# A change to a kernel

A Trainium2 kernel in raw Bass. Each change is traced through the code before it is run; then its result is given, and at the end why.

## The inputs

From the reference program:

~~~python
kernel_name = 'mk_audio_tower_d1_tok_audfeat512_r4_c4c472'
~~~

The reference program's inputs, by name, type and shape:

~~~text
x: float32 [32, 125, 23]
L0_tok_W: float32 [128, 115]
L0_tok_b: float32 [128]
L0_tok_gamma: float32 [128]
L0_tok_beta: float32 [128]
L0_attn_edge_index: int32 [2, 8192]
L0_attn_edge_attr: float32 [8192, 3]
L0_attn_q_w: float32 [128, 128]
L0_attn_q_b: float32 [128]
L0_attn_k_w: float32 [128, 128]
L0_attn_k_b: float32 [128]
L0_attn_v_w: float32 [128, 128]
L0_attn_v_b: float32 [128]
L0_attn_o_w: float32 [128, 128]
L0_attn_o_b: float32 [128]
L0_attn_eb_w: float32 [8, 3]
L0_attn_eb_b: float32 [8]
L0_ffn_Wr: float32 [128, 8]
L0_ffn_br: float32 [8]
L0_ffn_W1: float32 [8, 128, 512]
L0_ffn_b1: float32 [8, 512]
L0_ffn_W2: float32 [8, 512, 128]
L0_ffn_b2: float32 [8, 128]
~~~

## The kernel

This version passes the check below. Parts that the changes do not touch are left out, as marked.

~~~python
from contextlib import ExitStack
import numpy as np
import concourse.bass as bass
from concourse import mybir
F32 = mybir.dt.float32
BF16 = mybir.dt.bfloat16
I32 = mybir.dt.int32
ALU = mybir.AluOpType
ACT = mybir.ActivationFunctionType
AX = mybir.AxisListType
EPS = 1e-5
B, TF, DI = 32, 125, 23
CTX = 5
L = TF - CTX + 1
N = B * L
D = 128
H, HD = 8, 16
HB = 32
HG = 4
SEG = (L - 1) // 4
RUN = (SEG + CTX) * DI
CH = 4 * L
NCH = N // CH
PL = 2 * L
NP = B // 2
NEDGE = 8192
EF = NEDGE // 128
EG = 8
E, F = 8, 512
FC = F // 128
NT = (N + E * 127) // 128
RING = 12
NOROW = 8192
CAP = 4352
EARLY = 5
WX = E + D + 1
ROW = 2 * D + 2
GROUPS = tuple((b, 4) for b in range(0, B, 4))
NG = len(GROUPS)
# ... lines 40 to 42 left out
def build(nc, x, tok_W, tok_b, gamma, beta, edge_index, edge_attr, q_w, q_b, k_w, k_b, v_w, v_b, o_w, o_b,
          eb_w, eb_b, Wr, br, W1, b1, W2, b2, out):
    with ExitStack() as ctx:
        def sb(name, shape, dt=F32):
            return ctx.enter_context(nc.sbuf_tensor(name, shape, dt))
        def sem(name):
            return ctx.enter_context(nc.semaphore(name))
        region_d = nc.dram_tensor("region_d", [E * CAP, ROW], F32, kind="Internal").ap()
        psS = ctx.enter_context(nc.psum_tensor("psS", [128, 4, 512], F32))
        psO = ctx.enter_context(nc.psum_tensor("psO", [128, 512], F32))
        psU = ctx.enter_context(nc.psum_tensor("psU", [128, 512], F32))
        psB = ctx.enter_context(nc.psum_tensor("psB", [128, 2, 512], F32))
# ... lines 55 to 57 left out
        before = sb("before", [128, 128], BF16)
# ... lines 59 to 67 left out
        ones_e = sb("ones_e", [128, E])
        pads = sb("pads", [128, ROW])
        col_iota = sb("col_iota", [128, EF * EG])
        minus_half = sb("minus_half", [128, 2])
# ... lines 72 to 129 left out
        V = sb("V", [128, 2, 2, H, HB])
        nmax = sb("nmax", [128, 128])
        PT = sb("PT", [128, 2, HG, 2, L])
# ... lines 133 to 138 left out
        rs2 = sb("rs2", [128, 8])
        rows = sb("rows", [128, B, E + ROW])
        lg = sb("lg", [128, 8, E])
        top = sb("top", [128, 2, 4])
# ... lines 143 to 146 left out
        picked_row = sb("picked_row", [128, 4, E])
        pos = sb("pos", [128, B], I32)
        early_n = sb("early_n", [128, E], I32)
        early_f = sb("early_f", [128, 2, E])
        early_to = sb("early_to", [128, E + 1])
        early_t = sb("early_t", [128, E + 1])
        early_skip = sb("early_skip", [128, E])
        next_row = sb("next_row", [128, E])
        slot_row = sb("slot_row", [128, 1])
        early_past = sb("early_past", [1, 2, NT1, E])
        early_at = sb("early_at", [1, NT1])
        all_t = sb("all_t", [128, E], I32)
        rest_t = sb("rest_t", [128, 2, E])
        base_e = sb("base_e", [128, E])
        lim = sb("lim", [128, 2, E])
        skip = sb("skip", [128, E])
        past = sb("past", [128, 3, E])
        slot = sb("slot", [128, 5])
        place = sb("place", [128, 3])
        eid = sb("eid", [1, NT], I32)
        row0 = sb("row0", [1, NT], I32)
        again = sb("again", [128, NT2], BF16)
        part0 = sb("part0", [128, 1])
        mask = sb("mask", [128, NT], I32)
        sidx = sb("sidx", [128, NT], I32)
        xg = sb("xg", [128, RING, ROW])
        xgT = sb("xgT", [128, 2, 128])
        W1_tile = sb("W1_tile", [128, 2, F])
        hT = sb("hT", [128, 2, F])
        resid = sb("resid", [128, RING, D])
        y_out = sb("y_out", [128, RING, D])
        l_x, l_tokW, l_proj, l_edges, l_cols, l_rows, l_ffn, l_attr, l_qkb, l_wr = map(
            sem, "l_x l_tokW l_proj l_edges l_cols l_rows l_ffn l_attr l_qkb l_wr".split())
        s_power, s_colio, s_seen = sem("s_power"), sem("s_colio"), sem("s_seen")
        a_keyT, a_1h, a_bits = sem("a_keyT"), sem("a_1h"), sem("a_bits")
        s_const, s_ident = sem("s_const"), sem("s_ident")
        s_rowset = sem("s_rowset")
        a_wt, a_w4, a_xt, a_y, a_bias = map(sem, "a_wt a_w4 a_xt a_y a_bias".split())
        a_wts, a_pat, a_relu, a_bst = map(sem, "a_wts a_pat a_relu a_bst".split())
        a_var, a_rstd, a_pool, a_ac = map(sem, "a_var a_rstd a_pool a_ac".split())
        a_chain, a_keyed, a_biasT, a_lasti, a_bpad, a_addk, a_vbm, a_vbo, a_ob, a_cen, a_wrc, a_owp, a_owx = map(
            sem, "a_chain a_keyed a_biasT a_lasti a_bpad a_addk a_vbm a_vbo a_ob a_cen a_wrc a_owp a_owx".split())
        s_S, s_nT, s_ST, s_PV, s_bT, s_OT, s_P = map(sem, "s_S s_nT s_ST s_PV s_bT s_OT s_P".split())
        s_h0, s_xn_T, s_k, s_q, s_V = map(sem, "s_h0 s_xn_T s_k s_q s_V".split())
        s_max, s_rd, s_on, s_qm, s_h1, s_sq2, s_x2 = map(sem, "s_max s_rd s_on s_qm s_h1 s_sq2 s_x2".split())
        s_kT, s_Vs, s_lg, s_sq1 = map(sem, "s_kT s_Vs s_lg s_sq1".split())
        s_exp, s_OTs, s_oT, s_h0T, s_h0k, s_xT, s_qs = map(sem, "s_exp s_OTs s_oT s_h0T s_h0k s_xT s_qs".split())
        s_v1, s_r1, s_xn, s_h0b, s_v2, s_r2 = map(sem, "s_v1 s_r1 s_xn s_h0b s_v2 s_r2".split())
        s_top = sem("s_top")
        r_oh, r_sum, r_seen, r_rank, r_pick, r_pos, r_cnt, r_chain, r_eid, r_row, r_again, r_mask, f_si = map(
            sem, "r_oh r_sum r_seen r_rank r_pick r_pos r_cnt r_chain r_eid r_row r_again r_mask f_si".split())
        d_early, d_rows, d_pads = sem("d_early"), sem("d_rows"), sem("d_pads")
        r_cnt1, r_slots = sem("r_cnt1"), sem("r_slots")
        s_pads, s_rowid = sem("s_pads"), sem("s_rowid")
        f_ld = [sem(f"f_ld{u}") for u in range(RING)]
        f_sca = [sem(f"f_sca{u}") for u in range(RING)]
        f_Xt, f_xT, f_L1, f_hA, f_hV, f_L2, f_rs, f_y = map(
            sem, "f_Xt f_xT f_L1 f_hA f_hV f_L2 f_rs f_y".split())
        f_b1, f_b1T, f_w1 = sem("f_b1"), sem("f_b1T"), sem("f_w1")
        N_CONST = 18
        PATCH_BANK = (3, 4, 5, 6, 7, 0, 3, 4)
        N_COLS, N_ROWS = 5, 4
        STEPS = B + 5
        def ranked(g):
            b0, nb = GROUPS[g]
            return b0 + nb + (5 if b0 + nb <= B - 8 else 6 if b0 + nb < B else 4)
        COUNT = ranked(EARLY - 1) + 1
        ALONG = STEPS - B
        def scatter_step(b):
            g = next(n for n, (b0, nb) in enumerate(GROUPS) if b0 <= b < b0 + nb)
            first, i = ranked(g) + 1, b - GROUPS[g][0]
            return first + (i if first < B else i // 2)
        def has(t, back, n=B):
            return 0 <= t - back < n
        def tile_out(s):
            return psB[:, 1, 0:D] if s < NT1 else (psO if s % 2 == 0 else psU)[:, 128:128 + D]
        def score_half(turned):
            return psS[0:L, :, turned * 256:turned * 256 + 256].rearrange("p j (a n) -> p j a n", a=2)[:, :, :, 0:L]
        block = ctx.enter_context(nc.Block())
        @block.sync
        def _(sp):
            sp.dma_start(edge_i[:, :, :], edge_index.rearrange("a (f p) -> f a p", p=128)).then_inc(l_edges, 16)
            sp.dma_start(tokW_sb[:, :], tok_W).then_inc(l_tokW, 16)
            for n, w in enumerate((q_w, k_w, v_w, o_w)):
                sp.dma_start(proj_in[:, n, :], w).then_inc(l_proj, 16)
            sp.dma_start(Wr_sb[:, :], Wr).then_inc(l_wr, 16)
            for n, v in enumerate((tok_b, gamma, beta, v_b, o_b)):
                sp.dma_start(col3[:, n:n + 1], v.rearrange("(p a) -> p a", a=1)).then_inc(l_cols, 16)
            sp.wait_ge(s_rowset, 4)
            for n, v in enumerate((q_b, k_b)):
                sp.dma_start(qk_row[0:1, n, :].rearrange("p (h c) -> p h c", c=HB)[:, :, 0:HD],
                             v.rearrange("(a h c) -> a h c", a=1, c=HD)).then_inc(l_qkb, 16)
            for t, v in ((br_bc, br), (ebb_bc, eb_b)):
                sp.dma_start(t[:, :], v.partition_broadcast(128)).then_inc(l_rows, 16)
            sp.dma_start(ebw_bc[:, :], eb_w.rearrange("h k -> (h k)").partition_broadcast(128)).then_inc(l_rows, 16)
            sp.dma_start(b2_bc[:, :], b2.rearrange("e d -> (e d)").partition_broadcast(128)).then_inc(l_rows, 16)
            sp.wait_ge(l_attr, 16)
            sp.dma_start(W1_sb[:, :].rearrange("d (e f) -> d e f", e=E), W1.rearrange("e d f -> d e f")).then_inc(l_ffn, 16)
            sp.dma_start(W2_sb[:, :].rearrange("h (g o) -> h g o", o=D),
                         W2.rearrange("e (c h) o -> h (e c) o", h=128)).then_inc(l_ffn, 16)
            sp.dma_start(b1_in[:, :], b1.rearrange("e (c h) -> (e c) h", h=128)).then_inc(l_ffn, 16)
            sp.wait_ge(s_pads, 2)
            sp.dma_start(region_d[0:E * CAP, :].rearrange("(e r) c -> r e c", r=CAP)[0:128, :, :],
                         pads[:, :].unsqueeze(1).to_broadcast([128, E, ROW])).then_inc(d_pads, 16)
            def first_row(s):
                return sp.value_load(row0[0:1, s:s + 1], min_val=0, max_val=E * CAP - 128)
            def load_rows(s, first):
                u = s % RING
                if s >= RING:
                    sp.wait_ge(f_sca[u], 16 * (s // RING))
                sp.dma_start(xg[:, u, :], region_d[bass.ds(first, 128), :]).then_inc(f_ld[u], 16)
            sp.wait_ge(r_row, 1)
            first = first_row(0)
# ... lines 260 to 268 left out
            for s in range(NT1 + 1, NT):
                load_rows(s, first_row(s))
            for u in range(RING):
                sp.wait_ge(f_sca[u], 16 * len(range(u, NT, RING)))
        @block.gpsimd
        def _(pool):
            pool.memset(ident[:, :], 0.0).then_inc(s_ident, 1)
            pool.wait_ge(s_ident, 1)
            pool.affine_select(out=ident[:, :], in_=ident[:, :], compare_op=ALU.not_equal, fill=1.0, base=0,
                               pattern=[[-1, 128]], channel_multiplier=1).then_inc(s_ident, 1)
            pool.memset(qk_row[:, :, :], 0.0).then_inc(s_rowset, 1)
            pool.wait_ge(s_rowset, 1)
            pool.memset(qk_row[:, 0, :].rearrange("p (h c) -> p h c", c=HB)[:, :, HD:HD + 1], 4.0).then_inc(s_rowset, 1)
            for g in range(2):
                pool.memset(qk_row[:, 1, g * 128:(g + 1) * 128].rearrange("p (h c) -> p h c", c=HB)[:, :, HD + 1 + g:HD + 2 + g],
                            1.0).then_inc(s_rowset, 1)
            pool.memset(before[:, :], 1.0).then_inc(s_const, 1)
            pool.memset(ones_bf[:, :], 1.0).then_inc(s_const, 1)
            pool.memset(ones_e[:, :], 1.0).then_inc(s_const, 1)
            pool.memset(minus_half[:, :], -0.5).then_inc(s_const, 1)
            pool.memset(qwT[:, :], 0.0).then_inc(s_const, 1)
            pool.memset(kwT[:, :], 0.0).then_inc(s_const, 1)
            pool.memset(bias_pad[:, :], 0.0).then_inc(s_const, 1)
            pool.memset(V[:, :, :, :, HD + 1:HB], 0.0).then_inc(s_const, 1)
            pool.memset(V[:, :, :, :, HD:HD + 1], 1.0).then_inc(s_const, 1)
            pool.memset(idX[:, E + D:WX], 1.0 / D).then_inc(s_const, 1)
            pool.memset(nmax[:, :], 0.0).then_inc(s_const, 1)
            fl = dict(allow_small_or_imprecise_dtypes=True)
            pool.iota(slot_iota[:, :], pattern=[[1, 128]], base=0, channel_multiplier=0, **fl).then_inc(s_const, 1)
            pool.iota(tile_iota[:, :], pattern=[[1, NT1]], base=0, channel_multiplier=0, **fl).then_inc(s_const, 1)
            pool.iota(tile_rows[:, :], pattern=[[128, NT1]], base=0, channel_multiplier=0, **fl).then_inc(s_const, 1)
            pool.iota(rank8[:, :], pattern=[[-1, E]], base=E, channel_multiplier=0, **fl).then_inc(s_const, 1)
            pool.iota(expert_iota[:, :], pattern=[[1, E]], base=0, channel_multiplier=0, **fl).then_inc(s_const, 1)
            pool.iota(power[:, 0, :], pattern=[[-128 // EG, EG]], base=127, channel_multiplier=1, **fl).then_inc(s_const, 1)
            pool.wait_ge(s_const, 17)
            pool.affine_select(out=before[:, :], in_=before[:, :], compare_op=ALU.is_ge, fill=0.0, base=-1,
                               pattern=[[1, 128]], channel_multiplier=-1).then_inc(s_const, 1)
            pool.affine_select(out=power[:, 0, :], in_=power[:, 0, :], compare_op=ALU.is_ge, fill=0.0, base=0,
                               pattern=[[-128 // EG, EG]], channel_multiplier=1).then_inc(s_power, 1)
            pool.wait_ge(s_power, 1)
            pool.affine_select(out=power[:, 0, :], in_=power[:, 0, :], compare_op=ALU.is_ge, fill=0.0, base=128 // EG - 1,
                               pattern=[[128 // EG, EG]], channel_multiplier=-1).then_inc(s_power, 1)
            pool.iota(col_iota[:, :], pattern=[[1, EF * EG]], base=1, channel_multiplier=0, **fl).then_inc(s_colio, 1)
            pool.iota(part0[:, :], pattern=[[0, 1]], base=0, channel_multiplier=1, **fl).then_inc(s_colio, 1)
            pool.iota(seen[:, :, :], pattern=[[0, NG + 1], [CAP, E]], base=0, channel_multiplier=0, **fl).then_inc(s_seen, 1)
            pool.wait_ge(s_seen, 1)
            pool.affine_select(out=seen[:, :, :], in_=seen[:, :, :], compare_op=ALU.is_ge, fill=0.0, base=-L,
                               pattern=[[0, NG + 1], [0, E]], channel_multiplier=1).then_inc(s_seen, 1)
            pool.iota(base_e[:, :], pattern=[[CAP, E]], base=0, channel_multiplier=0, **fl).then_inc(s_colio, 1)
            pool.iota(part_rows[:, :], pattern=[[0, 1]], base=0, channel_multiplier=128, **fl).then_inc(s_colio, 1)
            pool.memset(early_to[:, 0:1], 0.0).then_inc(s_colio, 1)
            pool.memset(early_t[:, E:E + 1], 0.0).then_inc(s_colio, 1)
            pool.memset(mask[:, 0:NT1], 0).then_inc(s_colio, 1)
            pool.memset(pads[:, 0:ROW - 1], 0.0).then_inc(s_pads, 1)
            pool.iota(pads[:, ROW - 1:ROW].bitcast(I32), pattern=[[0, 1]], base=NOROW, channel_multiplier=0).then_inc(s_pads, 1)
            pool.iota(rows[0:L, :, E + ROW - 1:E + ROW].bitcast(I32).rearrange("p b a -> p (b a)"), pattern=[[L, B]], base=0,
                      channel_multiplier=1).then_inc(s_rowid, 1)
            pool.wait_ge(a_var, 1)
            pool.tensor_scalar(bn_r[:, 0:1], bn_mv[:, 1:2], 1.0, EPS, ALU.mult, ALU.add).then_inc(a_pool, 1)
            pool.wait_ge(a_pool, 1)
            pool.tensor_tensor(bn_r[:, 1:2], bn_r[:, 0:1], minus_half[:, 0:1], ALU.pow).then_inc(a_rstd, 1)
            pool.wait_ge(a_lasti, 1)
            pool.indirect_dma_start(attr[0:L, :], None, edge_attr, bass.IndirectOffsetOnAxis(last_i[0:L, 0:1], 0),
                                    bounds_check=NEDGE - 1, oob_is_err=False).then_inc(l_attr, 16)
            def norm1(p):
                pool.wait_ge(s_sq1, 2 * p + 2)
                pool.tensor_scalar(var1[0:L, :], ss1[0:L, :], 1.0 / D, EPS, ALU.mult, ALU.add).then_inc(s_v1, 1)
                if p > 0:
                    pool.wait_ge(s_xn, 2 * p)
                pool.wait_ge(s_v1, p + 1)
                pool.tensor_tensor(rs1[0:L, :], var1[0:L, :], minus_half[0:L, :], ALU.pow).then_inc(s_r1, 1)
                if p > 0:
                    pool.wait_ge(s_xn_T, p)
                pool.wait_ge(s_r1, p + 1)
                pool.tensor_scalar(xn[0:L, 0, :], h0k[0:L, p % 2, 0, E:E + D], rs1[0:L, 0:1], 0.0, ALU.mult, ALU.add).then_inc(s_xn, 1)
                pool.tensor_scalar(xn[0:L, 1, :], h0k[0:L, p % 2, 1, E:E + D], rs1[0:L, 1:2], 0.0, ALU.mult, ALU.add).then_inc(s_xn, 1)
            def biased_rows(p):
                pool.wait_ge(a_ob, 1)
                pool.tensor_tensor(rows[0:L, 2 * p:2 * p + 2, 0:WX], h0k[0:L, p % 2, :, :],
                                   ob_bc[0:L, :].unsqueeze(1).to_broadcast([L, 2, WX]), ALU.add).then_inc(s_h0b, 1)
            def logits(g):
                b0, nb = GROUPS[g]
                v = b0 % 8
                if g > 1:
                    pool.wait_ge(s_top, 4 * g - 6)
                pool.wait_ge(s_r2, b0 + nb)
                pool.tensor_tensor(lg[0:L, v:v + nb, :], rows[0:L, b0:b0 + nb, 0:E],
                                   rs2[0:L, v:v + nb].unsqueeze(2).to_broadcast([L, nb, E]), ALU.mult).then_inc(s_lg, 1)
                pool.wait_ge(s_lg, 2 * g + 1)
                pool.tensor_tensor(lg[0:L, v:v + nb, :], lg[0:L, v:v + nb, :],
                                   br_bc[0:L, :].unsqueeze(1).to_broadcast([L, nb, E]), ALU.add).then_inc(s_lg, 1)
            def rstd2(b):
                c = slice(b % 4, b % 4 + 1)
                pool.wait_ge(s_sq2, b + 1)
                pool.tensor_scalar(var2[0:L, c], ss2[0:L, c], 1.0 / D, EPS, ALU.mult, ALU.add).then_inc(s_v2, 1)
                pool.wait_ge(s_v2, b + 1)
                if b >= 8:
                    pool.wait_ge(s_x2, b - 7)
                pool.tensor_tensor(rs2[0:L, b % 8:b % 8 + 1], var2[0:L, c], minus_half[0:L, 0:1], ALU.pow).then_inc(s_r2, 1)
                for g in range(NG):
                    if GROUPS[g][0] + GROUPS[g][1] == b + 1:
                        logits(g)
            def scatter_rows(b):
                g = next(n for n, (b0, nb) in enumerate(GROUPS) if b0 <= b < b0 + nb)
                pool.wait_ge(r_pos, g + 1)
                pool.wait_ge(s_x2, b + 1)
                pool.indirect_dma_start(region_d, bass.IndirectOffsetOnAxis(pos[0:L, b:b + 1], 0), rows[0:L, b, E:E + ROW], None,
                                        bounds_check=E * CAP - 1, oob_is_err=False).then_inc(d_early if b < B1 else d_rows, 16)
            def scatter_out(s):
                u = s % RING
                pool.wait_ge(f_si, s + 1)
                pool.wait_ge(f_y, s + 1)
                pool.indirect_dma_start(out, bass.IndirectOffsetOnAxis(sidx[:, s:s + 1], 0), y_out[:, u, :], None,
                                        bounds_check=N - 1, oob_is_err=False).then_inc(f_sca[u], 16)
            pool.wait_ge(s_rowid, 1)
            pool.wait_ge(l_rows, 16 * N_ROWS)
            for q in range(3):
                norm1(q)
                biased_rows(q)
            done = 0
            for t in range(B):
                p = t // 2
                if t == 8:
                    pool.wait_ge(d_pads, 16)
                if t % 2 == 1 and t > 1 and p + 2 < NP:
                    biased_rows(p + 2)
                if has(t, 4) and t >= B - 1:
                    rstd2(t - 4)
                while done < B and scatter_step(done) <= t and done <= t - 8:
                    scatter_rows(done)
                    done += 1
                if t % 2 == 0 and t > 0 and p + 2 < NP:
                    norm1(p + 2)
                if has(t, 4) and t < B - 1:
                    rstd2(t - 4)
            for t in range(B, STEPS):
                if t == B + 3:
                    for b in range(done, B - 6):
                        scatter_rows(b)
                    done = B - 6
                if has(t, 4):
                    rstd2(t - 4)
                while done < B and scatter_step(done) <= t:
                    scatter_rows(done)
                    done += 1
            for b in range(done, B):
                scatter_rows(b)
            for s in range(NT):
                scatter_out(s)
        @block.scalar
        def _(act):
            act.dma_start(xs[:, :], bass.AP(x.tensor, 0, [[TF * DI, B], [SEG * DI, 4], [1, RUN]])).then_inc(l_x, 16)
            for t in range(8):
                act.wait_ge(a_xt, t + 1)
                bank = banks[PATCH_BANK[t]]
                ni = min(4, SEG - 4 * t)
                dst = patT[0:CTX * DI, :].rearrange("p (b l) -> p b l", l=L)[:, :, 0:4 * SEG] \
                    .rearrange("p b (j i) -> p i b j", i=SEG)[:, 4 * t:4 * t + ni]
                src = bank[0:CTX * DI, 0:128 * ni].rearrange("p (i b j) -> p i b j", i=ni, j=4)
                act.activation(dst, src, ACT.Identity).then_inc(a_pat, 1)
# ... lines 429 to 447 left out
            def batch_norm(p):
                if p > 0:
                    act.wait_ge(s_h0, p)
                act.activation(h0T[:, :], yT[:, p * PL:(p + 1) * PL], ACT.Identity, bias=bn_ac[:, 1:2],
                               scale=bn_ac[:, 0:1]).then_inc(s_h0T, 1)
            def h0_copy(p, bank):
                act.wait_ge(s_h0, p + 1)
                if p > 1:
                    act.wait_ge(s_h0b, p - 1)
                act.activation(h0k[0:L, p % 2, :, :], bank[0:L, 0:2 * WX].rearrange("p (k d) -> p k d", k=2),
                               ACT.Identity).then_inc(s_h0k, 1)
            def xT_copy(p, bank):
                act.wait_ge(s_xn_T, p + 1)
                if p >= 2:
                    act.wait_ge(s_V, p - 1)
                act.activation(xT[:, p % 2, :], bank[:, 0:PL], ACT.Identity).then_inc(s_xT, 1)
            def q_copy(p, bank):
                act.wait_ge(s_q, p + 1)
                for g in range(2):
                    act.activation(qT[:, p % 2, g, :], bank[:, g * PL:(g + 1) * PL], ACT.Identity,
                                   bias=qk_col[:, g:g + 1], scale=0.25).then_inc(s_qs, 1)
            def v_copy(p, bank):
                act.wait_ge(s_V, p + 1)
                if p >= 2:
                    act.wait_ge(s_PV, 2 * p - 2)
                act.activation(V[0:L, p % 2, :, :, 0:HD], bank[0:L, 0:2 * D].rearrange("p (k h c) -> p k h c", k=2, c=HD),
                               ACT.Identity).then_inc(s_Vs, 1)
            tile_expert = [None, None]
            def W1_copy(s):
                e = act.value_load(eid[0:1, s:s + 1], min_val=0, max_val=E - 1)
                if s >= 2:
                    act.wait_ge(f_L1, s - 1)
                act.activation(W1_tile[:, s % 2, :], W1_sb[:, bass.ds(e * F, F)], ACT.Identity).then_inc(f_w1, 1)
                tile_expert[s % 2] = e
            def xgT_copy(s):
                act.wait_ge(f_Xt, s + 1)
                if s >= 2:
                    act.wait_ge(f_L1, s - 1)
                act.activation(xgT[:, s % 2, :], psB[:, 0, 0:128], ACT.Identity).then_inc(f_xT, 1)
            def relu(s):
                e = tile_expert[s % 2]
                act.wait_ge(f_L1, s + 1)
                if s >= 2:
                    act.wait_ge(f_L2, s - 1)
                for c in range(FC // 2):
                    ins = act.activation(hT[:, s % 2, c * 128:(c + 1) * 128], psS[:, s % 2, c * 128:(c + 1) * 128], ACT.Relu,
                                         bias=b1T[:, bass.ds(e * FC + c, 1)])
                ins.then_inc(f_hA, 1)
            def ffn_tile(s, end):
                if s + 1 < end:
                    W1_copy(s + 1)
                    xgT_copy(s + 1)
                relu(s)
# ... lines 501 to 514 left out
            def turned_copy(b):
                act.wait_ge(s_OT, b + 1)
                act.activation(oT[:, :], psO[:, 256:256 + L], ACT.Identity).then_inc(s_oT, 1)
            def exponent(b):
                act.wait_ge(s_ST, b + 1)
                if b + 1 < B:
                    act.wait_ge(s_max, b + 2)
                if b >= 2:
                    act.wait_ge(s_PV, b - 1)
                act.activation(PT[0:L, b % 2, :, :, :], score_half(1), ACT.Exp).then_inc(s_exp, 1)
            def sums_copy(b):
                act.wait_ge(s_PV, b + 1)
                act.activation(OTs[:, :, :], psO[:, 0:256].rearrange("p (a n) -> p a n", a=2)[:, :, 0:L],
                               ACT.Identity).then_inc(s_OTs, 1)
            def scaled_rows(b):
                act.wait_ge(s_r2, b + 1)
                act.activation(rows[0:L, b, WX:WX + D], rows[0:L, b, E:E + D], ACT.Identity,
                               scale=rs2[0:L, b % 8:b % 8 + 1]).then_inc(s_x2, 1)
            for t in range(B):
# ... lines 534 to 590 left out
        def _(dve):
            links = [0]
            def link(ins, chain=a_chain, count=links):
                count[0] += 1
                ins.then_inc(chain, 1)
                dve.wait_ge(chain, count[0])
            dve.wait_ge(s_ident, 2)
            dve.tensor_scalar(idX[:, E:E + D], ident[:, :], -1.0 / D, None, ALU.add).then_inc(a_cen, 1)
            dve.wait_ge(l_edges, 16)
            link(dve.tensor_copy(edge_f[:, :, :], edge_i[:, :, :]))
# ... lines 601 to 607 left out
            link(dve.tensor_copy(power[:, 1, :].bitcast(I32), power[:, 0, :]))
            link(dve.tensor_scalar(power[:, 2, :].bitcast(I32), power[:, 1, :].bitcast(I32), 23, None, ALU.logical_shift_left))
            dve.tensor_copy(power_bf[:, :], power[:, 2, :]).then_inc(s_power, 1)
            dve.wait_ge(a_wt, 1)
# ... lines 612 to 629 left out
            dve.wait_ge(a_bits, 8)
            dve.wait_ge(s_colio, 1)
            link(dve.scalar_tensor_tensor(out=col_hit[0:L, :], in0=bits, scalar=0.0, in1=col_iota[0:L, :],
                                          op0=ALU.is_gt, op1=ALU.mult))
# ... lines 634 to 639 left out
            link(dve.scalar_tensor_tensor(out=picked[0:L, :], in0=col_iota[0:L, :], scalar=found[0:L, 0:1], in1=bits,
                                          op0=ALU.is_equal, op1=ALU.mult, accum_out=found[0:L, 1:2]))
            link(dve.tensor_scalar(found[0:L, 2:3].bitcast(I32), found[0:L, 1:2].bitcast(I32), 23, None,
                                   ALU.arith_shift_right))
            link(dve.tensor_copy(last[0:L, 0:1], found[0:L, 2:3].bitcast(I32)))
            link(dve.scalar_tensor_tensor(out=last[0:L, 0:1], in0=found[0:L, 0:1], scalar=float(128 // EG),
                                          in1=last[0:L, 0:1], op0=ALU.mult, op1=ALU.add))
            link(dve.tensor_scalar(last[0:L, 1:2], found[0:L, 0:1], 0.0, None, ALU.is_gt))
            dve.tensor_scalar(last_i[0:L, :], last[0:L, 0:1], -127.0 - 128 // EG, 0.0, ALU.add, ALU.max).then_inc(a_lasti, 1)
            dve.wait_ge(a_owp, 1)
            dve.tensor_copy(owX[:, :], banks[4][:, 0:WX]).then_inc(a_owx, 1)
            def squares1(p):
                dve.wait_ge(s_h0k, p + 1)
                if p > 0:
                    dve.wait_ge(s_v1, p)
                    dve.wait_ge(s_sq1, 2 * p)
                for k in range(2):
                    dve.scalar_tensor_tensor(out=sq1[0:L, k, :], in0=h0k[0:L, p % 2, k, E:E + D], scalar=1.0, in1=h0k[0:L, p % 2, k, E:E + D],
                                             op0=ALU.mult, op1=ALU.mult, accum_out=ss1[0:L, k:k + 1]).then_inc(s_sq1, 1)
# ... lines 659 to 667 left out
            dve.tensor_scalar(bias_pad[0:L, :].rearrange("p (h c) -> p h c", c=HB)[:, :, HD], ebias[0:L, :],
                              last[0:L, 1:2], None, ALU.mult).then_inc(a_bpad, 1)
            dve.wait_ge(a_biasT, 1)
            dve.wait_ge(a_wts, 7)
            for g in range(2):
                ins = dve.tensor_scalar(addK[:, g, :], banks[5][:, g * 128:g * 128 + L], qk_col[:, 2 + g:3 + g], None, ALU.add)
            ins.then_inc(a_addk, 1)
            dve.wait_ge(a_addk, 1)
            def k_copy(p):
                dve.wait_ge(s_k, p + 1)
                if p >= 2:
                    dve.wait_ge(s_ST, 2 * p - 2)
                dve.tensor_tensor(kT[:, p % 2, :, :].rearrange("p g (k m) -> p g k m", m=L),
                                  psB[:, 0, 0:2 * PL].rearrange("p (g k m) -> p g k m", g=2, m=L),
                                  addK[:, :, :].unsqueeze(2).to_broadcast([128, 2, 2, L]), ALU.add).then_inc(s_kT, 1)
            def expert_max(g):
                b0, nb = GROUPS[g]
                v = b0 % 8
                dve.wait_ge(s_lg, 2 * g + 2)
                dve.tensor_reduce(top[0:L, 0, 0:nb], lg[0:L, v:v + nb, :], AX.X, ALU.max).then_inc(s_top, 1)
                dve.wait_ge(s_top, 4 * g + 1)
                dve.tensor_tensor(eq[0:L, 0, 0:nb, :], lg[0:L, v:v + nb, :],
                                  top[0:L, 0, 0:nb].unsqueeze(2).to_broadcast([L, nb, E]), ALU.is_equal).then_inc(s_top, 1)
            def expert_rank(g):
                b0, nb = GROUPS[g]
                dve.wait_ge(s_top, 4 * g + 2)
                dve.tensor_tensor(eq[0:L, 1, 0:nb, :], eq[0:L, 0, 0:nb, :],
                                  rank8[0:L, :].unsqueeze(1).to_broadcast([L, nb, E]), ALU.mult).then_inc(s_top, 1)
                dve.wait_ge(s_top, 4 * g + 3)
                dve.tensor_reduce(top[0:L, 1, 0:nb], eq[0:L, 1, 0:nb, :], AX.X, ALU.max).then_inc(s_top, 1)
            def expert_onehot(g):
                b0, nb = GROUPS[g]
                dve.wait_ge(s_top, 4 * g + 4)
                dve.tensor_tensor(oh_bf[0:L, b0:b0 + nb, :], rank8[0:L, :].unsqueeze(1).to_broadcast([L, nb, E]),
                                  top[0:L, 1, 0:nb].unsqueeze(2).to_broadcast([L, nb, E]), ALU.is_equal).then_inc(r_oh, 1)
            def expert_seen(g):
                b0, nb = GROUPS[g]
                dve.wait_ge(r_oh, g + 1)
                with nc.allow_low_precision("whole numbers up to 32"):
                    dve.tensor_reduce(oh_sum[0:L, :], oh_bf[0:L, b0:b0 + nb, :].rearrange("p b e -> p e b"), AX.X,
                                      ALU.add).then_inc(r_sum, 1)
                dve.wait_ge(r_sum, g + 1)
                dve.tensor_tensor(seen[0:L, g + 1, :], seen[0:L, g, :], oh_sum[0:L, :], ALU.add).then_inc(r_seen, 1)
            def rows_picked(g):
                b0, nb = GROUPS[g]
                dve.wait_ge(r_rank, g + 1)
                dve.tensor_tensor(picked_row[0:L, 0:nb, :], psO[0:L, 384:384 + nb * E].rearrange("p (b e) -> p b e", e=E),
                                  oh_bf[0:L, b0:b0 + nb, :], ALU.mult).then_inc(r_pick, 1)
            def row_places(g):
                b0, nb = GROUPS[g]
                dve.wait_ge(r_pick, g + 1)
                with nc.allow_low_precision("whole numbers"):
                    dve.tensor_reduce(pos[0:L, b0:b0 + nb], picked_row[0:L, 0:nb, :], AX.X, ALU.add).then_inc(r_pos, 1)
            rl = [0]
            def rlink(ins):
                link(ins, r_chain, rl)
            def early_tiles():
                rlink(dve.tensor_scalar(early_n[:, :], early_n[:, :], 7, None, ALU.logical_shift_right))
                rlink(dve.tensor_copy(early_f[:, 0, :], early_n[:, :]))
                rlink(dve.tensor_tensor_scan(early_f[:, 1, :], ones_e[:, :], early_f[:, 0, :], 0.0, ALU.mult, ALU.add))
                rlink(dve.tensor_scalar(early_to[:, 1:E + 1], early_f[:, 1, :], float(NT1), None, ALU.min))
                rlink(dve.tensor_tensor(early_t[:, 0:E], early_to[:, 1:E + 1], early_to[:, 0:E], ALU.subtract))
            def early_experts():
                rlink(dve.tensor_scalar(early_skip[:, :], early_t[:, 0:E], -128.0, float(CAP), ALU.mult, ALU.add))
                rlink(dve.tensor_scalar(next_row[:, :], early_t[:, 1:E + 1], 128.0, float(CAP), ALU.mult, ALU.add))
                rlink(dve.scalar_tensor_tensor(out=slot_row[:, :], in0=early_t[:, 0:1], scalar=128.0, in1=part_rows[:, :],
                                               op0=ALU.mult, op1=ALU.add))
                rlink(dve.tensor_tensor(early_past[0:1, 0, :, :], early_to[0:1, 1:E + 1].unsqueeze(1).to_broadcast([1, NT1, E]),
                                        tile_iota[0:1, :].unsqueeze(2).to_broadcast([1, NT1, E]), ALU.is_le))
            def early_rows():
                with nc.allow_low_precision("whole numbers"):
                    dve.tensor_reduce(eid[0:1, 0:NT1], early_past[0:1, 0, :, :], AX.X, ALU.add).then_inc(r_eid, 1)
                rlink(dve.tensor_tensor(early_past[0:1, 1, :, :], early_past[0:1, 0, :, :],
                                        early_skip[0:1, :].unsqueeze(1).to_broadcast([1, NT1, E]), ALU.mult))
                rlink(dve.tensor_reduce(early_at[0:1, :], early_past[0:1, 1, :, :], AX.X, ALU.add))
                dve.tensor_tensor(row0[0:1, 0:NT1], early_at[0:1, :], tile_rows[0:1, :], ALU.add).then_inc(r_row, 1)
            def finish_rows(s):
                u = s % RING
                if s >= RING:
                    dve.wait_ge(f_sca[u], 16 * (s // RING))
                dve.wait_ge(f_L2, s + 1)
                dve.wait_ge(f_rs, s + 1)
                dve.tensor_tensor(y_out[:, u, :], tile_out(s), resid[:, u, :], ALU.add).then_inc(f_y, 1)
            def tile_expert(s):
                return dve.value_load(eid[0:1, s:s + 1], min_val=0, max_val=E - 1)
            def ffn_relu(s, e):
                dve.wait_ge(f_L1, s + 1)
                if s >= 2:
                    dve.wait_ge(f_L2, s - 1)
                for c in range(FC // 2, FC):
                    ins = dve.tensor_scalar(hT[:, s % 2, c * 128:(c + 1) * 128], psS[:, 2 + s % 2, c % 2 * 128:(c % 2 + 1) * 128],
                                            b1T[:, bass.ds(e * FC + c, 1)], 0.0, ALU.add, ALU.max)
                ins.then_inc(f_hV, 1)
            def ffn_resid(s, e):
                u = s % RING
                dve.wait_ge(f_ld[u], 16 * (s // RING + 1))
                dve.tensor_tensor(sidx[:, s:s + 1], xg[:, u, ROW - 1:ROW].bitcast(I32), mask[:, s:s + 1], ALU.bitwise_or).then_inc(f_si, 1)
                dve.scalar_tensor_tensor(out=resid[:, u, :], in0=xg[:, u, 0:D], scalar=xg[:, u, D:D + 1],
                                         in1=b2_bc[:, bass.ds(e * D, D)], op0=ALU.add, op1=ALU.add).then_inc(f_rs, 1)
            def ffn_tile(s, begin):
                e = tile_expert(s)
                ffn_relu(s, e)
                ffn_resid(s, e)
                if s > begin:
                    finish_rows(s - 1)
            k_copy(0)
            def places(g):
                rows_picked(g)
                row_places(g)
                expert_seen(g)
            def experts(g):
                expert_max(g)
                expert_rank(g)
                expert_onehot(g)
# ... lines 782 to 791 left out
            def first_sublayer(b):
                dve.wait_ge(s_h0b, b // 2 + 1)
                dve.tensor_tensor(rows[0:L, b, 0:WX], psU[0:L, 121:121 + WX], rows[0:L, b, 0:WX], ALU.add).then_inc(s_h1, 1)
                dve.wait_ge(s_h1, b + 1)
                if b >= 2:
                    dve.wait_ge(s_sq2, b - 1)
                if b >= 4:
                    dve.wait_ge(s_v2, b - 3)
                dve.scalar_tensor_tensor(out=sq2[0:L, b % 2, :], in0=rows[0:L, b, E:E + D], scalar=1.0, in1=rows[0:L, b, E:E + D],
                                         op0=ALU.mult, op1=ALU.mult, accum_out=ss2[0:L, b % 4:b % 4 + 1]).then_inc(s_sq2, 1)
            for t in range(B):
                p, even = t // 2, t % 2 == 0
                dve.wait_ge(s_S, t + 1)
                if t > 0:
                    dve.wait_ge(s_ST, t)
                dve.tensor_reduce(nmax[0:L, :].rearrange("p (j c) -> p j c", c=HB)[:, :, HD + 1:HD + 3], score_half(0),
                                  AX.X, ALU.max, negate=True).then_inc(s_max, 1)
                for g in range(NG):
                    if ranked(g) == t:
                        dve.wait_ge(s_oT, t - 3)
                        rows_picked(g)
                if t == COUNT:
                    dve.wait_ge(r_cnt1, 1)
                    dve.wait_ge(s_oT, t - 3)
                    rlink(dve.tensor_copy(early_n[:, :], psO[:, 416:416 + E]))
                if not even and p + 1 < NP:
                    k_copy(p + 1)
                dve.wait_ge(s_nT, t + 1)
                dve.tensor_tensor(qm[:, :, :], qT[:, p % 2, :, t % 2 * L:t % 2 * L + L],
                                  psU[:, 0:L].unsqueeze(1).to_broadcast([128, 2, L]), ALU.add).then_inc(s_qm, 1)
                if even and p + 2 < NP:
                    squares1(p + 2)
                for g in range(NG):
                    if ranked(g) == t:
                        row_places(g)
                        expert_seen(g)
                if has(t, 4):
                    dve.wait_ge(s_P, t - 3)
                if has(t, 3):
                    divided(t - 3)
                if has(t, 4):
                    first_sublayer(t - 4)
                for g in range(NG):
                    if ranked(g) - 1 == t:
                        experts(g)
                if t == COUNT:
                    early_tiles()
                if t == COUNT + 1:
                    early_experts()
                if t == COUNT + 3:
                    early_rows()
            dve.wait_ge(l_ffn, 48)
            dve.wait_ge(f_b1T, 1)
            dve.wait_ge(r_eid, 1)
            dve.wait_ge(s_colio, 7)
            e = tile_expert(0)
            for t in range(B, STEPS):
                s = t - B
                if has(t, 3):
                    dve.wait_ge(s_P, t - 3)
                    divided(t - 3)
                if has(t, 3) and has(t, 4):
                    first_sublayer(t - 4)
                if s >= 2:
                    finish_rows(s - 2)
                ffn_relu(s, e)
                e_next = tile_expert(s + 1)
                for g in range(NG):
                    if ranked(g) == t < STEPS - 1:
                        places(g)
                if has(t, 4) and not has(t, 3):
                    dve.wait_ge(s_P, t - 3)
                    first_sublayer(t - 4)
                    ffn_resid(s, e)
                for g in range(NG):
                    if ranked(g) - 1 == t:
                        experts(g)
                    if ranked(g) == t == STEPS - 1:
                        places(g)
                if has(t, 3) or not has(t, 4):
                    ffn_resid(s, e)
                e = e_next
            finish_rows(ALONG - 2)
            def rest_tiles():
                dve.wait_ge(r_cnt, 1)
                counted = psU[:, 0:E]
                rlink(dve.tensor_scalar(all_t[:, :], counted, 127.0, None, ALU.add))
                dve.tensor_scalar(lim[:, 0, :], counted, -128.0, 0.0, ALU.add, ALU.max).then_inc(r_slots, 1)
                rlink(dve.tensor_scalar(all_t[:, :], all_t[:, :], 7, None, ALU.logical_shift_right))
                dve.wait_ge(r_slots, 1)
                dve.tensor_tensor(lim[:, 1, :], lim[:, 0, :], base_e[:, :], ALU.add).then_inc(r_slots, 1)
                rlink(dve.tensor_tensor(rest_t[:, 0, :], all_t[:, :], early_t[:, 0:E], ALU.subtract))
                dve.scalar_tensor_tensor(out=skip[:, :], in0=all_t[:, :], scalar=-128.0, in1=next_row[:, :],
                                         op0=ALU.mult, op1=ALU.add).then_inc(r_slots, 1)
                rlink(dve.tensor_tensor_scan(rest_t[:, 1, :], ones_e[:, :], rest_t[:, 0, :], 0.0, ALU.mult, ALU.add))
                rlink(dve.scalar_tensor_tensor(out=past[:, 0, :], in0=rest_t[:, 1, :], scalar=part0[:, 0:1], in1=ones_e[:, :],
                                               op0=ALU.is_le, op1=ALU.mult, accum_out=slot[:, 0:1]))
            def rest_rows():
                dve.wait_ge(r_slots, 3)
                dve.scalar_tensor_tensor(out=past[:, 1, :], in0=past[:, 0, :], scalar=1.0, in1=skip[:, :],
                                         op0=ALU.mult, op1=ALU.mult, accum_out=slot[:, 1:2]).then_inc(r_slots, 1)
                dve.scalar_tensor_tensor(out=past[:, 2, :], in0=expert_iota[:, :], scalar=slot[:, 0:1], in1=lim[:, 1, :],
                                         op0=ALU.is_equal, op1=ALU.mult, accum_out=slot[:, 2:3]).then_inc(r_slots, 1)
                dve.wait_ge(r_slots, 4)
                rlink(dve.tensor_tensor(slot[:, 3:4], slot[:, 1:2], slot_row[:, :], ALU.add))
                dve.tensor_scalar(place[:, 0:1], slot[:, 0:1], float(E - 1), None, ALU.min).then_inc(r_slots, 1)
                dve.wait_ge(r_slots, 5)
                rlink(dve.tensor_tensor(place[:, 1:2], slot[:, 3:4], slot[:, 2:3], ALU.min))
                dve.wait_ge(r_slots, 6)
                rlink(dve.tensor_tensor(place[:, 2:3], slot[:, 3:4], place[:, 1:2], ALU.subtract))
                dve.tensor_scalar(again[0:NT2, :], ident[0:NT2, 0:NT2], place[0:NT2, 2:3], None, ALU.mult).then_inc(r_again, 1)
            for s in range(ALONG, NT1):
                ffn_relu(s, e)
# ... lines 905 to 923 left out
        def _(pe):
            def patches(t):
                if t == 5:
                    pe.wait_ge(a_wts, 1)
                if t > 5:
                    pe.wait_ge(a_pat, t - 5)
                for i in range(4 * t, min(4 * t + 4, SEG + 1)):
                    ins = pe.transpose(banks[PATCH_BANK[t]][0:CTX * DI, (i - 4 * t) * 128:(i - 4 * t + 1) * 128],
                                       xs[:, i * DI:(i + CTX) * DI], ident[:, :])
                ins.then_inc(a_xt, 1)
            def edge_bits(c):
                pe.wait_ge(a_1h, c + 1)
                for f in range(8 * c, 8 * c + 8):
                    ins = pe.matmul(banks[2][0:L, f * EG:(f + 1) * EG], target1h[:, f, :], power_bf[:, :], start=True, stop=True)
                ins.then_inc(a_bits, 1)
# ... lines 939 to 975 left out
            def transpose_h0(p, bank):
                pe.wait_ge(s_h0T, p + 1)
                for k in range(2):
                    ins = pe.matmul(bank[0:L, k * WX:(k + 1) * WX], h0T[:, k * L:(k + 1) * L], idX[:, :], start=True, stop=True)
                ins.then_inc(s_h0, 1)
            def transpose_xn(p, bank):
                pe.wait_ge(s_xn, 2 * p + 2)
                for k in range(2):
                    ins = pe.transpose(bank[:, k * L:(k + 1) * L], xn[0:L, k, :], ident[0:L, 0:L])
                ins.then_inc(s_xn_T, 1)
            def idle_product(n):
                for _ in range(n):
                    pe.matmul(banks[0][:, 0:512], ident[0:CTX * DI, :], patT[0:CTX * DI, 0:512], start=True, stop=True)
            def project(p, g, bank, w):
                pe.wait_ge(s_xT, p + 1)
                return pe.matmul(bank[:, g * PL:(g + 1) * PL], w[:, g * 128:(g + 1) * 128], xT[:, p % 2, :],
                                 start=True, stop=True)
            def values(p, bank):
                pe.wait_ge(s_xT, p + 1)
                for k in range(2):
                    ins = pe.matmul(bank[0:L, k * D:(k + 1) * D], xT[:, p % 2, k * L:(k + 1) * L], vwT[:, :],
                                    start=True, stop=True)
                ins.then_inc(s_V, 1)
            def scores(t):
                p, n0 = t // 2, t % 2 * L
                for a in range(2):
                    for j in range(HG):
                        rws = slice(j * HB, (j + 1) * HB)
                        ins = pe.matmul(psS[0:L, j, a * 128:a * 128 + L], qT[rws, p % 2, a, n0:n0 + L],
                                        kT[rws, p % 2, a, n0:n0 + L], start=True, stop=True)
                ins.then_inc(s_S, 1)
            def scores_T(t):
                p, n0 = t // 2, t % 2 * L
                for a in range(2):
                    for j in range(HG):
                        rws = slice(j * HB, (j + 1) * HB)
                        ins = pe.matmul(psS[0:L, j, 256 + a * 128:256 + a * 128 + L], kT[rws, p % 2, a, n0:n0 + L],
                                        qm[rws, a, :], start=True, stop=True)
                ins.then_inc(s_ST, 1)
# ... lines 1015 to 1034 left out
            for g in range(2):
                ins = pe.transpose(banks[5][:, g * 128:g * 128 + L], bias_pad[0:L, g * 128:(g + 1) * 128], ident[0:L, 0:L])
            ins.then_inc(a_biasT, 1)
            for g in range(2):
                ins = project(0, g, banks[7], qwT)
            ins.then_inc(s_q, 1)
            transpose_h0(2, psO)
            def rank_rows(g):
                b0, nb = GROUPS[g]
                pe.wait_ge(r_oh, g + 1)
                if g > 0:
                    pe.wait_ge(r_seen, g)
                to = psO[0:L, 384:384 + nb * E]
                pe.matmul(to, before[0:L, 0:L], oh_bf[0:L, b0:b0 + nb, :].rearrange("p b e -> p (b e)"), start=True, stop=False)
                for j in range(nb - 1):
                    pe.matmul(psO[0:L, 384 + (j + 1) * E:384 + nb * E], ones_bf[0:L, 0:L],
                              oh_bf[0:L, b0 + j, :].unsqueeze(1).to_broadcast([L, nb - 1 - j, E]), start=False, stop=False)
                pe.matmul(to, ones_bf[0:L + 1, 0:L], seen[0:L + 1, g, :].unsqueeze(1).to_broadcast([L + 1, nb, E]),
                          start=False, stop=True).then_inc(r_rank, 1)
            def transpose_rows(s):
                pe.wait_ge(f_ld[s % RING], 16 * (s // RING + 1))
                if s > 0:
                    pe.wait_ge(f_xT, s)
                pe.transpose(psB[:, 0, 0:128], xg[:, s % RING, D + 1:2 * D + 1], ident[:, :]).then_inc(f_Xt, 1)
            def tile_expert(s):
                return pe.value_load(eid[0:1, s:s + 1], min_val=0, max_val=E - 1)
            def ffn_second(s, e):
                pe.wait_ge(f_hA, s + 1)
                pe.wait_ge(f_hV, s + 1)
                if 0 < s < NT1:
                    pe.wait_ge(f_y, s)
                elif s >= NT1:
                    pe.wait_ge(f_y, s - 1)
                for c in range(FC):
                    ins = pe.matmul(tile_out(s), hT[:, s % 2, c * 128:(c + 1) * 128],
                                    W2_sb[:, bass.ds(e * F + c * D, D)], start=(c == 0), stop=(c == FC - 1))
                ins.then_inc(f_L2, 1)
            def ffn_first(s):
                pe.wait_ge(f_w1, s + 1)
                if s >= 2:
                    pe.wait_ge(f_hA, s - 1)
                    pe.wait_ge(f_hV, s - 1)
                for c in range(FC):
                    ins = pe.matmul(psS[:, c // 2 * 2 + s % 2, c % 2 * 128:(c % 2 + 1) * 128],
                                    W1_tile[:, s % 2, c * 128:(c + 1) * 128], xgT[:, s % 2, :],
                                    start=True, stop=True)
                ins.then_inc(f_L1, 1)
            def ffn_tile(s, end):
                pe.wait_ge(f_xT, s + 1)
                if s + 1 < end:
                    transpose_rows(s + 1)
                ffn_first(s)
                ffn_second(s - 1, tile_expert(s - 1))
            pe.wait_ge(s_colio, 7)
            pe.wait_ge(s_seen, 2)
            pe.wait_ge(a_addk, 1)
            pe.wait_ge(a_ob, 1)
            pe.wait_ge(s_xT, 1)
            def turn(b):
                pe.wait_ge(s_on, b + 1)
                pe.transpose(psO[:, 256:256 + L], on[0:L, :], ident[0:L, 0:L]).then_inc(s_OT, 1)
            def turn_back(b):
                pe.wait_ge(s_OTs, b + 1)
                for a in range(2):
                    ins = pe.transpose(psU[0:L, 258 + a * 113:258 + a * 113 + 128], OTs[:, a, :], ident[:, :])
                ins.then_inc(s_bT, 1)
            def output(b):
                pe.wait_ge(s_oT, b + 1)
                pe.matmul(psU[0:L, 121:121 + WX], oT[:, :], owX[:, :], start=True, stop=True).then_inc(s_P, 1)
            def weigh(b):
                pe.wait_ge(s_exp, b + 1)
                pe.wait_ge(s_Vs, b // 2 + 1)
                if b >= 2:
                    pe.wait_ge(s_oT, b - 1)
                for a in range(2):
                    for j in range(HG):
                        ins = pe.matmul(psO[j * HB:(j + 1) * HB, a * 128:a * 128 + L], V[0:L, b // 2 % 2, b % 2, a * HG + j, :],
                                        PT[0:L, b % 2, j, a, :], start=True, stop=True)
                ins.then_inc(s_PV, 1)
            for t in range(B):
                p, even = t // 2, t % 2 == 0
                if has(t, 2):
                    pe.wait_ge(s_exp, t - 1)
                if t > 0:
                    pe.wait_ge(s_max, t)
                if even:
                    pe.wait_ge(s_kT, p + 1)
                    pe.wait_ge(s_qs, 2 * p + 2)
                scores(t)
                if has(t, 1):
                    pe.wait_ge(s_qm, t)
                    scores_T(t - 1)
                if t == COUNT:
                    pe.wait_ge(r_seen, EARLY)
                    pe.wait_ge(s_OTs, t - 2)
                    pe.wait_ge(s_oT, t - 4)
                    pe.matmul(psO[:, 416:416 + E], ones_bf[0:L, :], seen[0:L, EARLY, :], start=True, stop=True).then_inc(r_cnt1, 1)
                if has(t, 4):
                    pe.wait_ge(s_OTs, t - 2)
                    turn(t - 4)
                if has(t, 5):
                    pe.wait_ge(s_h1, t - 4)
                if has(t, 3):
                    turn_back(t - 3)
                if t == 0:
                    pe.wait_ge(s_h0k, 3)
                    transpose_xn(1, psO)
# ... lines 1142 to 1257 left out
_INS = ['x', 'L0_tok_W', 'L0_tok_b', 'L0_tok_gamma', 'L0_tok_beta', 'L0_attn_edge_index', 'L0_attn_edge_attr',
# ... lines 1259 to 1261 left out
def kernel(**inputs):
# ... lines 1263 to 1266 left out
    for name in _INS:
        a = np.ascontiguousarray(inputs[name])
        arrays[f"in_{name}"] = a
        args.append(nc.dram_tensor(f"in_{name}", a.shape, mybir.dt.from_np(a.dtype), kind="ExternalInput").ap())
    out = nc.dram_tensor("out_0", (N, D), F32, kind="ExternalOutput").ap()
# ... lines 1272 to 1275 left out
~~~

## The check

Each version is built for the chip and then run in the instruction-level simulator with its race detector on. The run must end, and the outputs must be finite and agree with the reference within bounds. A version can fail by a data race, a semaphore race, a deadlock, NaN or inf, wrong values, a read of memory that it has not written, or a refusal by the build. The simulator fills memory that was never written with NaN and refuses most reads of bytes that still belong to an earlier tile. The race detector takes semaphore waits and drains, with what follows from them, as order. Queue order serves between TensorE's matmuls and transposes, except in the row-tile case below; on another engine it does not order a compute instruction's write after an earlier compute instruction's read, whatever the distance. It also counts as data races, when nothing orders them, two engines on one PSUM bank and 32-partition quadrant, reads included; two matmuls from different row tiles of one tiling mode into one bank and quadrant; and two Pool instructions in which different Q7 cores both read or both write the same 16 partitions, the cores being counted from each operand's start partition. A wait on an engine's compute instruction covers its earlier compute instructions. Most reads of SBUF or PSUM bytes last written under another tensor's name are refused, padding included.

## Change 1, to the kernel above

~~~diff
--- before.py
+++ after.py
@@ -319,6 +319,7 @@
             pool.memset(early_to[:, 0:1], 0.0).then_inc(s_colio, 1)
             pool.memset(early_t[:, E:E + 1], 0.0).then_inc(s_colio, 1)
             pool.memset(mask[:, 0:NT1], 0).then_inc(s_colio, 1)
+            pool.memset(pos[:, :], E * CAP).then_inc(s_colio, 1)
             pool.memset(pads[:, 0:ROW - 1], 0.0).then_inc(s_pads, 1)
             pool.iota(pads[:, ROW - 1:ROW].bitcast(I32), pattern=[[0, 1]], base=NOROW, channel_multiplier=0).then_inc(s_pads, 1)
             pool.iota(rows[0:L, :, E + ROW - 1:E + ROW].bitcast(I32).rearrange("p b a -> p (b a)"), pattern=[[L, B]], base=0,
@@ -372,7 +373,7 @@
                 g = next(n for n, (b0, nb) in enumerate(GROUPS) if b0 <= b < b0 + nb)
                 pool.wait_ge(r_pos, g + 1)
                 pool.wait_ge(s_x2, b + 1)
-                pool.indirect_dma_start(region_d, bass.IndirectOffsetOnAxis(pos[0:L, b:b + 1], 0), rows[0:L, b, E:E + ROW], None,
+                pool.indirect_dma_start(region_d, bass.IndirectOffsetOnAxis(pos[:, b:b + 1], 0), rows[:, b, E:E + ROW], None,
                                         bounds_check=E * CAP - 1, oob_is_err=False).then_inc(d_early if b < B1 else d_rows, 16)
             def scatter_out(s):
                 u = s % RING
@@ -843,7 +844,7 @@
             dve.wait_ge(l_ffn, 48)
             dve.wait_ge(f_b1T, 1)
             dve.wait_ge(r_eid, 1)
-            dve.wait_ge(s_colio, 7)
+            dve.wait_ge(s_colio, 8)
             e = tile_expert(0)
             for t in range(B, STEPS):
                 s = t - B
@@ -1085,7 +1086,7 @@
                     transpose_rows(s + 1)
                 ffn_first(s)
                 ffn_second(s - 1, tile_expert(s - 1))
-            pe.wait_ge(s_colio, 7)
+            pe.wait_ge(s_colio, 8)
             pe.wait_ge(s_seen, 2)
             pe.wait_ge(a_addk, 1)
             pe.wait_ge(a_ob, 1)
~~~

### Trace

1. The hunks, in order.
 - Pool gains `pool.memset(pos[:, :], E * CAP)`, which adds an eighth increment to `s_colio` and writes the [128, 32] I32 tensor `pos`.
 - `scatter_rows` widens its offsets from `pos[0:L, b:b + 1]` to `pos[:, b:b + 1]` and its source from `rows[0:L, b, E:E + ROW]` to `rows[:, b, E:E + ROW]`, 128 partitions instead of L = 125 - 5 + 1 = 121.
 - DVE's wait before the tail loop goes from 7 to 8 on `s_colio`.
 - PE's wait before its main loop goes from 7 to 8.

2. Does the `s_colio` count reach 8? Pool increments it at `col_iota` (1), `part0` (2), `base_e` (3), `part_rows` (4), `early_to` (5), `early_t` (6), `mask` (7) and `pos` (8). No wait on PE or DVE stands between the start of the Pool block and the memset; Pool's own waits there are on `s_ident`, `s_rowset`, `s_const` 17, `s_power` 1 and `s_seen` 1, all met by Pool's instructions. The first wait on another engine's work, `pool.wait_ge(a_var, 1)`, comes later. The printed waits of 8 can therefore be met, and no cycle arises.

3. Is the memset legal, and does its value skip rows? E * CAP = 8 * 4352 = 34816, below 2^24, so the value is exact in I32. The tensor is in SBUF and starts at partition 0, as do the neighbouring memsets of `mask` and `pads`, so each core keeps its own 16 partitions. `bounds_check=E * CAP - 1` is 34815, so 34816 is just past the end, and `oob_is_err=False` makes it a skip. The seven extra partitions, 121 to 127, are thus meant to write nothing to `region_d`.

4. Could the memset race with DVE's `tensor_reduce(pos[0:L, b0:b0 + nb], ...)`? DVE's own wait of 8 comes only after its main loop, while group 0 is placed at step `ranked(0)` = 0 + 4 + 5 = 9, inside that loop. The order can come through another engine. `row_places(0)` waits `r_pick` 1, from `rows_picked(0)`, which waits `r_rank` 1. That increment is on the last matmul of PE's `rank_rows(0)`. The function's call is in left-out lines, but its definition precedes `pe.wait_ge(s_colio, 8)` and `r_rank` depends on `r_oh`, which DVE raises at `experts(0)`, step 8. DVE reaches step 8 only after `s_S` 9, and `scores` on PE runs in the loop after the wait of 8. The chain memset, PE wait, `s_S`, DVE closes the write-after-write for group 0. Groups 4 (`ranked` 25) and 7 (32 + 4 = 36) come later on the same chain.

5. Is the offset read ordered? For b = 0 Pool waits `r_pos` 1 and `s_x2` 1; for b = 16, `r_pos` 5 and `s_x2` 17; for b = 31, `r_pos` 8 and `s_x2` 32. `r_pos` follows the DVE write, which follows the memset by step 4. Partitions 0 to 120 hold DVE's places and 121 to 127 hold 34816. All 128 offsets are written before they are read.

6. Who writes the new source bytes, `rows[121:128, b, 8:266]`? The printed writers of `rows` are:
 - Pool's `iota(rows[0:L, :, E + ROW - 1:E + ROW]...)`;
 - `biased_rows`, into `rows[0:L, 2 * p:2 * p + 2, 0:WX]`;
 - `first_sublayer`, into `rows[0:L, b, 0:WX]`;
 - `scaled_rows`, into `rows[0:L, b, WX:WX + D]`.

 Together these cover columns 0 to 136, 137 to 264 and 265, but only partitions 0 to 120. The diff sets `pos` on all partitions and adds no write to `rows` there. `rows` has its own name, and a value left by another tensor would not serve either.

7. Does the skip by index close that? The bound acts on the destination row. The source operand still names 128 partitions of 258 words, seven of which were never written and hold the simulator's NaN. The Trainium skill does not say that a skipped index removes the source read. No printed line keeps those bytes out of the operand. First occurrence: b = 0, the first `scatter_rows`, on every schedule. If the skip were applied before the source is read, nothing bad would reach `region_d`, because no row 34816 exists; that leaves some room for a pass.

8. Remaining place: does the wider DMA disturb its waiters? The increment stays 16 per scatter, so counts on `d_early` and `d_rows` are unchanged. The skill's DMA page makes 128 partitions divide over 16 engines, where 121 gives 11, so the change is plainly about spreading descriptors. That affects speed, not completion counts.

9. Weighing: semaphore counts, ordering on `pos` and the bound all hold. What remains is the source operand over partitions 121 to 127, unwritten under any name in printed lines and read by every scatter from b = 0 on. The forecast is a refusal for reading never-written memory, with a pass possible only if skipped rows are not fetched.

Verdict before the run: it reads memory that it has not written, or goes out of bounds (chance of passing: 30 in 100).

### Result

The version read memory that it had not written, or went out of bounds.

~~~text
RuntimeError: Attempt to read data for sbuf tensor rows (id: 86) accessed memory that's partially uninitialized
~~~

## Trying a fix

Step 6 found this fault: the message names `rows` (id 86) as partially uninitialized, which fits partitions 121 to 127 of the widened `rows[:, b, E:E + ROW]`. A repair that keeps the widened scatter must write columns 8 to 265 there, ordered before every later writer and the scatters.

~~~diff
--- before.py
+++ after.py
@@ -323,4 +323,6 @@
             pool.memset(pads[:, 0:ROW - 1], 0.0).then_inc(s_pads, 1)
             pool.iota(pads[:, ROW - 1:ROW].bitcast(I32), pattern=[[0, 1]], base=NOROW, channel_multiplier=0).then_inc(s_pads, 1)
+            pool.memset(rows[:, :, E:E + ROW], 0.0).then_inc(s_rowid, 1)
+            pool.wait_ge(s_rowid, 1)
             pool.iota(rows[0:L, :, E + ROW - 1:E + ROW].bitcast(I32).rearrange("p b a -> p (b a)"), pattern=[[L, B]], base=0,
                       channel_multiplier=1).then_inc(s_rowid, 1)
@@ -382,5 +384,5 @@
                 pool.indirect_dma_start(out, bass.IndirectOffsetOnAxis(sidx[:, s:s + 1], 0), y_out[:, u, :], None,
                                         bounds_check=N - 1, oob_is_err=False).then_inc(f_sca[u], 16)
-            pool.wait_ge(s_rowid, 1)
+            pool.wait_ge(s_rowid, 2)
             pool.wait_ge(l_rows, 16 * N_ROWS)
             for q in range(3):
~~~

The memset fills all 128 source partitions. The wait of 1 orders it before the iota, and the wait of 2 keeps the iota before `biased_rows`; `s_h0b` and `s_r2` carry the order to DVE and ScalarE. No space is added. The remaining risks are a left-out early use of `rows` or of `s_rowid`, and a left-out wait on `s_colio` disturbed by its eighth increment. None is visible, so a pass is likely. Chance of passing: 86 in 100.

The patched version passed the check.

The run confirms that writing the spare source bytes ends the refusal, with the widened scatter and its `pos` fill kept; the patched version was not run on a chip. It defines source bytes that no row of `region_d` is meant to receive, so the results are the same and the patch likely only quiets the check. It writes more than needed, since later writers cover partitions 0 to 120, and the row-id `iota` and later Pool work now wait for that memset. A memset of `rows[96:128, :, E:E + ROW]` at the same place would write less. Its Q7 cores are counted from partition 96, so it would also need `pool.wait_ge(s_pads, 2)` before it, because the Pool instructions before it write those partitions with other cores. No run tested the two waits alone.

## Why change 1 failed

The rule that decides is the check's: most reads of memory that the version has not written are refused, and here that applies to the whole source operand. In the simulator, `bounds_check` with `oob_is_err=False` does not take the skipped partitions out of the source read. Before the change, `rows[0:L, b, E:E + ROW]` kept the spare partitions out of the operand. By the code's bound, a chip should drop the stale rows, so likely only the checker objects; that was not run.

The trace in hindsight. The forecast was right, by the real cause. Step 6 decided it, and its list of writers and its partitions hold.

Step 7 left open whether a skipped index also skips the source read. The result settles that for the simulator: it does not. The chip's behaviour stays untested.

Step 4 leaned on the call of `rank_rows`, which is left out. Its chain from the memset to `s_S` rests on printed lines and holds; the patched version keeps that `pos` memset and passes. Step 8's remark that the change aims at spreading descriptors is a guess.

To carry over. When an indirect DMA scatter is widened from 0:L to all partitions and the extra offsets are set out of bounds, check that the source's extra partitions are written too: the bound acts on the destination row, and the simulator still checks the source.
